# Release of the relu_out buffer, placement of relu on the scalar engine, and a two-part attention sum for the last layer

A Trainium2 kernel in raw Bass, reviewed for correctness before it was run.

## The reference

~~~python
import numpy as np
import jax
import jax.numpy as jnp
def _softmax(x, axis=-1):
    return jax.nn.softmax(x, axis=axis)
def _gelu(x):
    return jax.nn.gelu(x, approximate=True)
def _silu(x):
    return jax.nn.silu(x)
def _sigmoid(x):
    return jax.nn.sigmoid(x)
def _layernorm(x, axis=-1, eps=1e-5):
    m = jnp.mean(x, axis=axis, keepdims=True)
    v = jnp.var(x, axis=axis, keepdims=True)
    return (x - m) / jnp.sqrt(v + eps)
def _scatter_add(tgt, idx, src, axis=0):
    return tgt.at[idx].add(src)
def _segment_sum(src, seg, n):
    return jax.ops.segment_sum(src, seg, n)
kernel_name = 'mk_conv_seq_d1_conv_nchw128_b465c2'
def setup_inputs(seed: int = 0):
    np.random.seed(seed)
    _w = jnp.asarray
    def _rec_inputs():
        import jax
        import jax.numpy as jnp
        _gk = jax.random.key(seed)
        x = -0.0005153 + 1.001 * jax.random.normal(jax.random.fold_in(_gk, 1), (32, 128, 28, 28), jnp.float32)
        return x
    x = _rec_inputs()
    def _L0_conv_setup():
        import jax, jax.numpy as jnp
        from jax import lax
        import numpy as np
        B, C, H, W, L = (32, 128, 28, 28, 8)
        HID = C
        R = C // 4
        def _lin(x, w, b):
            return x @ w.T + b
        def _cell(x, w1, b1, w2, b2):
            return _lin(jax.nn.relu(_lin(x, w1, b1)), w2, b2)
        def _dsu(inp, hx, cx, p):
            gates = _cell(inp, p['ih_w1'], p['ih_b1'], p['ih_w2'], p['ih_b2']) + _cell(hx, p['hh_w1'], p['hh_b1'], p['hh_w2'], p['hh_b2'])
            i_g, f_g, c_g = jnp.split(gates, 3, axis=-1)
            ncx = jax.nn.sigmoid(f_g) * cx + jax.nn.sigmoid(i_g) * jnp.tanh(c_g)
            nhx = jax.nn.sigmoid(ncx)
            return (nhx, ncx)
        def _attention(x, k, v):
            q = x.mean((-2, -1))
            if k is None:
                return (x, q[:, None, :], x[:, None])
            scores = jnp.einsum('bc,btc->bt', q, k) / jnp.sqrt(jnp.float32(q.shape[-1]))
            w = jax.nn.softmax(scores, axis=-1)
            ctx = jnp.einsum('bt,btchw->bchw', w, v)
            xo = x + ctx
            return (xo, jnp.concatenate([k, q[:, None, :]], axis=1), jnp.concatenate([v, xo[:, None]], axis=1))
        key = jax.random.key(seed)
        ks = jax.random.split(key, 8)
        rn = lambda k, sh, s: jax.random.normal(k, sh, dtype=jnp.float32) * s
        return {'x': jax.random.normal(ks[0], (B, C, H, W), dtype=jnp.float32), 'conv_w': rn(ks[1], (L, C, C, 3, 3), 0.02), 'conv_b': jnp.zeros((L, C), jnp.float32), 'ih_w1': rn(ks[2], (R, C), 0.05), 'ih_b1': jnp.zeros((R,), jnp.float32), 'ih_w2': rn(ks[3], (3 * HID, R), 0.05), 'ih_b2': jnp.zeros((3 * HID,), jnp.float32), 'hh_w1': rn(ks[4], (R, HID), 0.05), 'hh_b1': jnp.zeros((R,), jnp.float32), 'hh_w2': rn(ks[5], (3 * HID, R), 0.05), 'hh_b2': jnp.zeros((3 * HID,), jnp.float32)}
    _L0_conv_all = _L0_conv_setup()
    _L0_conv_in = {k: v for k, v in _L0_conv_all.items() if k in ('conv_w', 'conv_b', 'ih_w1', 'ih_b1', 'ih_w2', 'ih_b2', 'hh_w1', 'hh_b1', 'hh_w2', 'hh_b2', )}
    del _L0_conv_all
    return {
        "x": x,
        "L0_conv_conv_w": _L0_conv_in["conv_w"],
        "L0_conv_conv_b": _L0_conv_in["conv_b"],
        "L0_conv_ih_w1": _L0_conv_in["ih_w1"],
        "L0_conv_ih_b1": _L0_conv_in["ih_b1"],
        "L0_conv_ih_w2": _L0_conv_in["ih_w2"],
        "L0_conv_ih_b2": _L0_conv_in["ih_b2"],
        "L0_conv_hh_w1": _L0_conv_in["hh_w1"],
        "L0_conv_hh_b1": _L0_conv_in["hh_b1"],
        "L0_conv_hh_w2": _L0_conv_in["hh_w2"],
        "L0_conv_hh_b2": _L0_conv_in["hh_b2"],
    }
def reference(x, L0_conv_conv_w, L0_conv_conv_b, L0_conv_ih_w1, L0_conv_ih_b1, L0_conv_ih_w2, L0_conv_ih_b2, L0_conv_hh_w1, L0_conv_hh_b1, L0_conv_hh_w2, L0_conv_hh_b2):
    import jax
    import jax.numpy as jnp
    def _L0_conv_ref(x, conv_w, conv_b, ih_w1, ih_b1, ih_w2, ih_b2, hh_w1, hh_b1, hh_w2, hh_b2):
        import jax, jax.numpy as jnp
        from jax import lax
        import numpy as np
        B, C, H, W, L = (32, 128, 28, 28, 8)
        HID = C
        R = C // 4
        def _lin(x, w, b):
            return x @ w.T + b
        def _cell(x, w1, b1, w2, b2):
            return _lin(jax.nn.relu(_lin(x, w1, b1)), w2, b2)
        def _dsu(inp, hx, cx, p):
            gates = _cell(inp, p['ih_w1'], p['ih_b1'], p['ih_w2'], p['ih_b2']) + _cell(hx, p['hh_w1'], p['hh_b1'], p['hh_w2'], p['hh_b2'])
            i_g, f_g, c_g = jnp.split(gates, 3, axis=-1)
            ncx = jax.nn.sigmoid(f_g) * cx + jax.nn.sigmoid(i_g) * jnp.tanh(c_g)
            nhx = jax.nn.sigmoid(ncx)
            return (nhx, ncx)
        def _attention(x, k, v):
            q = x.mean((-2, -1))
            if k is None:
                return (x, q[:, None, :], x[:, None])
            scores = jnp.einsum('bc,btc->bt', q, k) / jnp.sqrt(jnp.float32(q.shape[-1]))
            w = jax.nn.softmax(scores, axis=-1)
            ctx = jnp.einsum('bt,btchw->bchw', w, v)
            xo = x + ctx
            return (xo, jnp.concatenate([k, q[:, None, :]], axis=1), jnp.concatenate([v, xo[:, None]], axis=1))
        p = dict(ih_w1=ih_w1, ih_b1=ih_b1, ih_w2=ih_w2, ih_b2=ih_b2, hh_w1=hh_w1, hh_b1=hh_b1, hh_w2=hh_w2, hh_b2=hh_b2)
        dn = ('NCHW', 'OIHW', 'NCHW')
        b = x.shape[0]
        k = v = None
        ht = jnp.zeros((1, b, HID), x.dtype)
        ct = jnp.zeros((1, b, HID), x.dtype)
        for idx in range(L):
            x = jax.nn.relu(lax.conv_general_dilated(x, conv_w[idx], (1, 1), 'SAME', dimension_numbers=dn) + conv_b[idx][None, :, None, None])
            seq = x.mean((-2, -1))
            nh, nc = _dsu(seq, ht[0], ct[0], p)
            ht, ct = (nh[None], nc[None])
            h_in, c_in = (ht[-1], ct[-1])
            if idx != 0:
                hx, cx = (h_in[0], c_in[0])
                kh, _ = _dsu(k, hx, cx, p)
                k = k * kh
                pooled = v.mean((-2, -1))
                vh, _ = _dsu(pooled, hx, cx, p)
                v = v * vh[..., None, None]
            x, k, v = _attention(x, k, v)
        return x
    def _gn(v, G=32, eps=1e-5):
        B_, C_, H_, W_ = v.shape
        g = v.reshape(B_, G, C_ // G, H_, W_)
        m = jnp.mean(g, axis=(2, 3, 4), keepdims=True)
        s = jnp.var(g, axis=(2, 3, 4), keepdims=True)
        return ((g - m) / jnp.sqrt(s + eps)).reshape(v.shape)
    def _ln_c(v, eps=1e-6):
        m = jnp.mean(v, axis=1, keepdims=True)
        s = jnp.var(v, axis=1, keepdims=True)
        return (v - m) / jnp.sqrt(s + eps)
    def _ln_t(v, eps=1e-5):
        m = jnp.mean(v, axis=-1, keepdims=True)
        s = jnp.var(v, axis=-1, keepdims=True)
        return (v - m) / jnp.sqrt(s + eps)
    def _to_tokens(v):
        B_, C_, H_, W_ = v.shape
        return v.reshape(B_, C_, H_ * W_).transpose(0, 2, 1)
    def _from_tokens(t, like):
        B_, C_, H_, W_ = like.shape
        return t.transpose(0, 2, 1).reshape(B_, C_, H_, W_)
    x = _L0_conv_ref(x, L0_conv_conv_w, L0_conv_conv_b, L0_conv_ih_w1, L0_conv_ih_b1, L0_conv_ih_w2, L0_conv_ih_b2, L0_conv_hh_w1, L0_conv_hh_b1, L0_conv_hh_w2, L0_conv_hh_b2)
    return x
_drawn_inputs = setup_inputs
def setup_inputs(seed=0):
    import zlib
    import numpy as np
    out = dict(_drawn_inputs(seed))
    spreads = {'L0_conv_conv_b': (0.0, 0.1),
     'L0_conv_ih_b1': (0.0, 0.8),
     'L0_conv_ih_b2': (0.0, 0.1),
     'L0_conv_hh_b1': (0.0, 0.8),
     'L0_conv_hh_b2': (0.0, 0.1)}
    factors = {'L0_conv_ih_w1': 8.0, 'L0_conv_ih_w2': 8.0, 'L0_conv_hh_w1': 3.311, 'L0_conv_hh_w2': 2.828}
    for name, (base, spread) in spreads.items():
        noise = np.random.default_rng([zlib.crc32(name.encode()), seed]).standard_normal(out[name].shape)
        drawn = base * np.exp(spread * noise) if base else spread * noise
        out[name] = jnp.asarray(drawn.astype(out[name].dtype))
    for name, factor in factors.items():
        out[name] = (out[name] * factor).astype(out[name].dtype)
    return out
~~~

## The kernel before

This version passed the check below.

Parts that the change does not touch are left out, as marked.

~~~python
import concourse.bass as bass
from concourse import mybir
from contextlib import ExitStack
B, C, H, W, L, R = 32, 128, 28, 28, 8, 32
PIX = H * W
HALF = W // 2
ROW = W + 2
STAGES = 4
ITERS = B + STAGES - 1
LOOP_FROM, LOOP_TO = STAGES + 1, B - 1
TAPS = 9
TERMS = 4
PAIRWISE = (0, 2)
GATES = 3
KW = 2 * R + 2
KEEP = [STAGES + 1 - min(t, 1) - t // 2 for t in range(L - 1)]
CUTS_DIRECT, CUTS_PAIRS = (3, 15, 48), (3, 15, 33)
SLOTS = 2 * STAGES
class Task:
    def __init__(self, i, half, stage):
        self.i, self.half, self.stage = i, half, stage
        self.layer = 2 * stage + half
        self.looped = not isinstance(i, int)
        self.gate_image = not self.looped and i == stage
        self.exists = self.looped or 0 <= i - stage < B
    def back(self, k):
        place = STAGES * self.half + self.stage - k
        return Task(self.i + place // SLOTS, place % SLOTS // STAGES, place % STAGES)
def slots_of(i):
    return [Task(i, half, stage) for half in range(2) for stage in range(STAGES)]
def tasks_of(i):
    return [t for t in slots_of(i) if t.exists]
def existing(task):
    return task if task.exists and (task.looped or 0 <= task.i < ITERS) else None
def before(task, weight):
    if task.looped or task.i >= LOOP_FROM:
        total = sum(weight(t) for i in range(LOOP_FROM) for t in tasks_of(i))
        if task.looped:
            total = total + (task.i - LOOP_FROM) * sum(weight(t) for t in tasks_of(LOOP_FROM))
        else:
            total += sum(weight(t) for i in range(LOOP_FROM, task.i) for t in tasks_of(i))
    else:
        total = sum(weight(t) for i in range(task.i) for t in tasks_of(i))
    for t in slots_of(task.i):
        if t.half == task.half and t.stage == task.stage:
            break
        if t.exists:
            total = total + weight(t)
    return total
def number(task):
    return before(task, lambda t: 1)
def attending(task):
    return before(task, lambda t: int(t.layer > 0))
def made_before(task, own):
    return 1 + before(task, lambda t: own(t) + int(starts_image(t))) + int(starts_image(task))
def feeding(task):
    return made_before(task, lambda t: int(t.layer < L - 1))
def forming(task):
    return made_before(task, lambda t: int(feeds_pairs(t)))
def starts_image(task):
    if task.half == 0 or (not task.looped and task.i + 1 >= B):
        return False
    return task.stage == 0
def prepared_in(slot):
    if slot.looped or slot.i >= STAGES - 1:
        return ()
    if slot.stage == STAGES - 1:
        return (2 * slot.i + 2 + slot.half,)
    return (1,) if (slot.i, slot.half, slot.stage) == (0, 0, 1) else ()
def pairwise(task):
    return int(task.stage in PAIRWISE)
def feeds_pairs(task):
    return task.layer < L - 1 and (task.layer + 1) // 2 in PAIRWISE
def banks_of(task):
    return (0, 1) if pairwise(task) else (2,)
def own_passes(prev):
    if prev is None or not prev.gate_image:
        return []
    return [("seq", prev)] + ([("upd", prev)] if prev.layer else [])
def ahead_pass(slot):
    nxt = existing(slot.back(-1))
    if nxt is not None and nxt.layer and not nxt.gate_image:
        return "upd", nxt
    return None
def pass_table():
    table, count, per_loop, loop_base = {}, 0, 0, 0
    for i in range(ITERS):
        if i == LOOP_FROM:
            loop_base = count
        for slot in slots_of(i):
            ahead = ahead_pass(slot)
            for kind, of in own_passes(existing(slot.back(1))) + ([ahead] if ahead else []):
                table[kind, of.i, of.half, of.stage] = count
                count += 1
# ... lines 95 to 97 left out
PASSES, LOOP_BASE, PER_LOOP = pass_table()
def pass_number(kind, task):
    if not task.looped:
        return PASSES[kind, task.i, task.half, task.stage]
    first = PASSES[kind, LOOP_FROM, task.half, task.stage]
    return first + (task.i - LOOP_FROM) * PER_LOOP
def dve_links(t):
    return 2 * t.layer
def conv_seq_kernel(nc, x, conv_w, conv_b, ih_w1, ih_b1, ih_w2, ih_b2, hh_w1, hh_b1, hh_w2, hh_b2, out):
    f32, f32r = mybir.dt.float32, mybir.dt.float32r
    ALU, ACT, AX = mybir.AluOpType, mybir.ActivationFunctionType, mybir.AxisListType
    with ExitStack() as ctx:
        def sb(name, shape, dt=f32):
            return ctx.enter_context(nc.sbuf_tensor(name, shape, dt))
        def ps(name):
            return ctx.enter_context(nc.psum_tensor(name, [128, 2, 512], f32))
        def sem(name):
            return ctx.enter_context(nc.semaphore(name))
# ... lines 116 to 120 left out
        op_hi = [sb(f"op_hi{b}", [128, TERMS, H, HALF] if b in PAIRWISE else [128, H, ROW], f32r)
                 for b in range(STAGES)]
        op_lo = [sb(f"op_lo{b}", [128, TERMS, H, HALF] if b in PAIRWISE else [128, H, ROW], f32r)
                 for b in range(STAGES)]
        terms = sb("terms", [128, TERMS, H, HALF])
        m1 = sb("m1", [128, H * HALF])
        hist_all = sb("hist_all", [128, sum(KEEP), PIX])
        hist = [hist_all[:, sum(KEEP[:t]):sum(KEEP[:t + 1])].rearrange("p s (h w) -> p s h w", h=H)
                for t in range(L - 1)]
        scratch = hist_all[:, sum(KEEP[:4]):sum(KEEP)].rearrange("p s n -> p (s n)")
# ... lines 131 to 136 left out
        w2_raw = scratch[:, at + 256:at + 256 + GATES * 2 * R].rearrange("p (g r) -> p g r", g=GATES)
        assert at + 256 + GATES * 2 * R <= KEEP[4] * PIX and 2 * C * TAPS <= (KEEP[5] + KEEP[6]) * PIX
        w_raw = scratch[:, KEEP[4] * PIX:KEEP[4] * PIX + 2 * C * TAPS].rearrange("p (b n) -> p b n", b=2)
        relu_out = sb("relu_out", [128, 2, H, W])
        x_in = sb("x_in", [128, PIX])
        x_out = sb("x_out", [128, PIX])
        state = sb("state", [128, STAGES, 3, L])
        pix_sum = sb("pix_sum", [128, 2, 1])
        query = sb("query", [128, 2, 1])
# ... lines 146 to 149 left out
        inv_sum = sb("inv_sum", [128, 2, 1])
        factors = sb("factors", [128, 2, L])
        pooled_terms = sb("pooled_terms", [128, 2, L])
        pooled = sb("pooled", [128, 2, 1])
# ... lines 154 to 168 left out
        SEQ = 15
# ... lines 170 to 203 left out
        pooled_ready = sem("pooled_ready")
        attended = sem("attended")
        state_ready = sem("state_ready")
        link = sem("link")
        hid_mm = sem("hid_mm")
        hid_relu = sem("hid_relu")
# ... lines 210 to 217 left out
        hh_mm = sem("hh_mm")
        hh_relu = sem("hh_relu")
        out_stored = sem("out_stored")
        block = ctx.enter_context(nc.Block())
        def lane(task):
            return (task.i - task.stage) % STAGES
        def slot_of(task, t):
            return (task.i - task.stage) % KEEP[t] if KEEP[t] > 1 else 0
        def two(task):
            return task.stage % 2
        def apart(eng, task):
            if task.looped:
                eng.wait_ge(consts_loaded, 16 * 9)
        def parities(ap):
            return ap.rearrange("p h (q j) -> p q h j", q=2)
        def walk(body, eng):
            for i in range(LOOP_FROM):
                for slot in slots_of(i):
                    body(slot)
            with eng.Fori(LOOP_FROM, LOOP_TO) as i:
                for slot in slots_of(i):
                    body(slot)
            for i in range(LOOP_TO, ITERS):
                for slot in slots_of(i):
                    body(slot)
            for slot in slots_of(ITERS)[:3]:
                body(slot)
        def pair_rows(l):
            return 3 * sum(k // 2 in PAIRWISE for k in range(l))
        def own_operand(t):
            return feeding(t), (t.layer + 1) // 2
        def image_operand(i):
            return feeding(Task(i - 1, 1, 0)) - 1 if not isinstance(i, int) or i else 0
        def image_terms(i):
            return forming(Task(i - 1, 1, 0)) - 1 if not isinstance(i, int) or i else 0
        def last_reader(stage, i, half):
            if half:
                return Task(i, 0, stage)
            if isinstance(i, int) and not 0 <= i - 1 - stage:
                return None
            return Task(i - 1, 1, stage)
        def wait_buffer_free(eng, stage, i, half):
            reader = last_reader(stage, i, half)
            if reader is not None:
                eng.wait_ge(conv_done, number(reader) + 1)
        @block.sync
        def _(sp):
            sp.dma_start(x_in[:, :], x[0].rearrange("c h w -> c (h w)")).then_inc(x_loaded, 16)
            sp.dma_start(w_raw[:, 0, :], conv_w[0].rearrange("o i a b -> o (i a b)")).then_inc(w_loaded[0], 16)
            sp.dma_start(w_raw[:, 1, :], conv_w[1].rearrange("o i a b -> o (i a b)")).then_inc(w_loaded[1], 16)
            loads = 0
            for dst, src in (
                (w1_raw[0:R, :], ih_w1), (w1_raw[R:2 * R, :], hh_w1),
                (w2_raw[:, :, 0:R], ih_w2.rearrange("(g c) r -> c g r", g=GATES)),
                (w2_raw[:, :, R:2 * R], hh_w2.rearrange("(g c) r -> c g r", g=GATES)),
# ... lines 273 to 277 left out
            ):
                sp.dma_start(dst, src).then_inc(consts_loaded, 16)
                loads += 1
            assert loads == 9
            def iteration(i):
                if not isinstance(i, int) or i + 1 < B:
                    sp.wait_ge(operand_ready, image_operand(i) + 1)
                    sp.dma_start(x_in[:, :], x[i + 1].rearrange("c h w -> c (h w)")).then_inc(x_loaded, 16)
                if isinstance(i, int) and i < STAGES - 1:
                    for l in (2 * i + 2, 2 * i + 3):
                        sp.wait_ge(w_transposed, 3 * (l - 1))
                        sp.dma_start(w_raw[:, l % 2, :], conv_w[l].rearrange("o i a b -> o (i a b)")).then_inc(
                            w_loaded[l % 2], 16)
                if not isinstance(i, int) or i >= STAGES - 1:
                    sp.wait_ge(attended, attending(Task(i, 1, STAGES - 1)) + 1)
                    sp.dma_start(out[i - (STAGES - 1)].rearrange("c h w -> c (h w)"), x_out[:, :]).then_inc(
                        out_stored, 16)
            for i in range(LOOP_FROM):
                iteration(i)
            with sp.Fori(LOOP_FROM, LOOP_TO) as i:
                iteration(i)
            for i in range(LOOP_TO, ITERS):
                iteration(i)
            sp.wait_ge(out_stored, 16 * B)
        @block.tensor
        def _(pe):
# ... lines 304 to 311 left out
            def prepare(l, slot):
                pe.wait_ge(w_loaded[l % 2], 16 * (l // 2 + 1))
                if slot is not None and number(slot):
                    pe.wait_ge(relu_done, number(slot))
                raw = w_raw[:, l % 2, :].rearrange("o (i k) -> o k i", k=TAPS)
                for r in range(3):
# ... lines 318 to 323 left out
                    last.then_inc(w_transposed, 1)
            def wait_bank_free(t, part):
                pair, u = banks_of(t)[part], t.back(1)
                if pair == 2 and not t.looped and t.i < STAGES:
                    pe.wait_ge(w_lo_done, 3 * min(L, 2 * t.i + 2 + t.half))
                while pair not in banks_of(u) or not u.exists:
                    if not u.looped and u.i < 0:
                        return
                    u = u.back(1)
                if not pairwise(u):
                    pe.wait_ge(relu_done, number(u) + 1)
                elif banks_of(u).index(pair) == 0:
                    pe.wait_ge(pair_taken, before(u, pairwise) + 1)
                else:
                    pe.wait_ge(sums_ready, before(u, pairwise) + 1)
            def conv(t, first, end):
                if first == end:
                    return
                l, at = t.layer, 0
                hi, lo = op_hi[t.stage], op_lo[t.stage]
                if first == 0:
                    pe.wait_ge(operand_ready, number(t) + 1)
                    wait_bank_free(t, 0)
                splits = ((w_hi[l], hi), (w_hi[l], lo), (w_lo[l], hi))
                for m in range(TERMS) if pairwise(t) else ():
                    for row in (1, 0, 2):
                        o0, o1 = max(0, 1 - row), H - max(0, row - 1)
                        for w, operand in splits:
                            if first <= at < end:
                                if at == 18:
                                    wait_bank_free(t, 1)
# ... lines 355 to 360 left out
                            at += 1
                for row in () if pairwise(t) else (1, 0, 2):
                    o0, o1 = max(0, 1 - row), H - max(0, row - 1)
                    for col in range(3):
                        starts = ((HALF + 1, 0), (1, HALF + 1), (HALF + 2, 1))[col]
                        for w, operand in splits:
                            for q in range(2):
                                if first <= at < end:
                                    mm = nc.tensor.matmul(
                                        conv_ps[banks_of(t)[0]][:, q, o0 * HALF:o1 * HALF], w[:, 3 * row + col, :],
# ... lines 371 to 408 left out
            def step(slot):
# ... lines 410 to 417 left out
                if ahead and not own:
                    gate_first(*ahead)
                if cur is not None:
                    conv(cur, cuts[0], cuts[1])
                if prev2 is not None and prev2.layer:
                    scores(prev2)
                if ahead and not own:
                    gate_second(*ahead)
                if cur is not None:
                    conv(cur, cuts[1], cuts[2])
                for kind, t in own:
                    gate_first(kind, t)
                    gate_second(kind, t)
                    if kind == "seq":
                        hidden_state(t.layer + 1)
                if ahead and own:
                    gate_first(*ahead)
                    gate_second(*ahead)
                if cur is not None:
                    conv(cur, cuts[2], end)
                for l in prepared_in(slot):
                    prepare(l, slot)
            pe.wait_ge(setup_copied, 4)
            pe.wait_ge(consts_set, 6)
            hidden_state(0)
            prepare(0, None)
            walk(step, pe)
        @block.scalar
        def _(act):
# ... lines 447 to 481 left out
            def gate_tanh(kind, t):
                d, cols = pass_number(kind, t), cols_of(kind, t)
                act.wait_ge(gates_mm, d + 1)
                if t.looped or d >= 1:
                    act.wait_ge(pass_done, d)
                nc.scalar.activation(gate_t[:, :, cols], gate_ps[:, :, cols], ACT.Tanh).then_inc(gates_tanh, 1)
# ... lines 488 to 491 left out
            def exponentials(t):
                act.wait_ge(max_ready, attending(t) + 1)
                nc.scalar.activation(weights[:, two(t), 0:t.layer], score_ps[:, 0:t.layer], ACT.Exp,
                                     bias=neg_max[:, two(t), :],
# ... lines 496 to 505 left out
            def split_image(i):
                n = image_operand(i)
                act.wait_ge(x_loaded, 16 * i + 16)
                if not isinstance(i, int) or i:
                    act.wait_ge(operand_ready, n)
                rows = x_in[:, :].rearrange("p (h w) -> p h w", h=H)
                edges(rows[:, :, 1:2], rows[:, :, W - 2:W - 1])
                split_terms(image_terms(i), 0, i, 0)
            def split(t):
                n, stage = own_operand(t)
                apart(act, t)
                if t.layer:
                    act.wait_ge(attended, attending(t) + 1)
                else:
                    act.wait_ge(relu_done, number(t) + 1)
                src = hist[t.layer][:, slot_of(t, t.layer) if not t.looped else
                                    (t.i - t.stage + 2 * KEEP[t.layer]) % KEEP[t.layer]]
                i, half = (t.i, 1) if t.half == 0 else (t.i + 1, 0)
                if feeds_pairs(t):
                    act.wait_ge(operand_ready, n)
                    edges(src[:, :, 0:1], src[:, :, W - 1:W])
                    split_terms(forming(t), stage, i, half)
                else:
                    wait_buffer_free(act, stage, i, half)
                    nc.scalar.activation(op_hi[stage][:, :, 1:W + 1], src, ACT.Copy).then_inc(hi_ready, 1)
            def take_m1(t):
                act.wait_ge(first_pair_done, before(t, pairwise) + 1)
                nc.scalar.activation(m1[:, :], conv_ps[banks_of(t)[0]][:, 0, 0:H * HALF], ACT.Copy).then_inc(
                    m1_ready, 1)
            def relu(t):
                n = number(t)
                if t.layer == 0:
                    apart(act, t)
                if pairwise(t):
                    act.wait_ge(sums_ready, before(t, pairwise) + 1)
                    src = parities(relu_out[:, two(t)])
                else:
                    act.wait_ge(conv_done, n + 1)
                    src = conv_ps[banks_of(t)[0]][:, :, 0:H * HALF].rearrange("p q (h j) -> p q h j", h=H)
                if t.looped or number(t.back(1)):
                    act.wait_ge(query_ready, number(t.back(1)))
                if t.looped or attending(t.back(1)):
                    act.wait_ge(attended, attending(t.back(1)))
                dst = hist[0][:, slot_of(t, 0)] if t.layer == 0 else relu_out[:, two(t)]
                nc.scalar.activation(parities(dst), src, ACT.Relu, bias=conv_bias[:, t.layer:t.layer + 1],
                                     accum_out=pix_sum[:, two(t), :]).then_inc(relu_done, 1)
            def step(slot):
                cur, prev, prev2, prev3 = (existing(slot.back(k)) for k in range(4))
                own, ahead = own_passes(prev), ahead_pass(slot)
                if ahead and not own:
                    gate_hidden(*ahead)
                if prev3 is not None:
                    if starts_image(prev3):
                        split_image(prev3.i + 1)
                    if prev3.layer < L - 1:
                        split(prev3)
                if ahead and not own:
                    gate_tanh(*ahead)
                if prev is not None:
                    relu(prev)
                if prev2 is not None and prev2.layer:
                    exponentials(prev2)
                if ahead and not own:
                    gate_cell(*ahead)
                for kind, t in own:
                    gate_hidden(kind, t)
                    gate_tanh(kind, t)
                    gate_cell(kind, t)
                    if kind == "seq":
                        hidden_state(t.layer + 1)
                if ahead and own:
                    gate_hidden(*ahead)
                    gate_tanh(*ahead)
                    gate_cell(*ahead)
                if cur is not None and pairwise(cur):
                    take_m1(cur)
                for l in prepared_in(slot):
                    prepare(l)
            act.wait_ge(consts_loaded, 16 * 9)
            act.wait_ge(consts_set, 6)
            hidden_state(0)
            prepare(0)
            split_image(0)
            walk(step, act)
        @block.vector
        def _(dve):
            nc.vector.memset(score_ones[:, :], float(C) ** -0.5).then_inc(consts_set, 1)
            for b in sorted(set(range(STAGES)) - set(PAIRWISE)):
                for op in (op_hi[b], op_lo[b]):
                    last = nc.vector.memset(op[:, :, 0:ROW:ROW - 1].bitcast(f32), 0.0)
            last.then_inc(consts_set, 1)
            nc.vector.memset(hidden[2 * R:KW, :, :], 1.0).then_inc(consts_set, 1)
            dve.wait_ge(consts_loaded, 16 * 9)
            nc.vector.tensor_scalar(w2[2 * R:KW, 0:256], w2[2 * R:KW, 0:256], 0.5, None, ALU.mult).then_inc(
                consts_set, 1)
            def prepare(l):
                for r in range(3):
                    n = 3 * l + r
                    if l // 2 in PAIRWISE:
                        g = pair_rows(l) + r
                        dve.wait_ge(w_gathered, g + 1)
                        nc.vector.tensor_tensor(outer, gathered[:, 2, :], gathered[:, 3, :], ALU.add)
                        nc.vector.tensor_scalar(half_middle, middle, 0.5, None, ALU.mult).then_inc(prep_link, 1)
                        dve.wait_ge(prep_link, g + 1)
                        nc.vector.scalar_tensor_tensor(gathered[:, 0, :], outer, 0.5, half_middle,
                                                       ALU.mult, ALU.add)
# ... lines 612 to 614 left out
                    else:
                        src = prep_ps[:, n % 2, 0:384].rearrange("p (k o) -> p k o", k=3)
                        rows = slice(3 * r, 3 * r + 3)
                    dve.wait_ge(w_hi_done, n + 1)
                    nc.vector.tensor_tensor(w_lo[l][:, rows, :], src, w_hi[l][:, rows, :].bitcast(f32),
                                            ALU.subtract).then_inc(w_lo_done, 1)
            def form(n, odd, even):
                if not isinstance(n, int) or n:
                    dve.wait_ge(operand_ready, n)
                nc.vector.tensor_tensor(terms[:, 0], even, odd, ALU.add)
                nc.vector.tensor_tensor(terms[:, 1], odd, even, ALU.subtract)
                nc.vector.tensor_tensor(terms[:, 2, :, 0:HALF - 1], even[:, :, 1:HALF], even[:, :, 0:HALF - 1],
                                        ALU.subtract)
                nc.vector.tensor_tensor(terms[:, 3, :, 1:HALF], odd[:, :, 0:HALF - 1], odd[:, :, 1:HALF],
                                        ALU.subtract).then_inc(terms_ready, 1)
            def form_image(i):
                dve.wait_ge(x_loaded, 16 * i + 16)
                rows = x_in[:, :].rearrange("p (h w) -> p h w", h=H)
                form(image_operand(i), rows[:, :, 1:W:2], rows[:, :, 0:W:2])
            def rest_terms(n, stage):
                dve.wait_ge(hi_ready, n + 1)
                nc.vector.tensor_tensor(op_lo[stage][:, :, :, :], terms[:, :, :, :],
                                        op_hi[stage][:, :, :, :].bitcast(f32),
                                        ALU.subtract).then_inc(operand_ready, 1)
            def rest(t):
                if t.layer == L - 1:
                    return
                n, stage = own_operand(t)
                if feeds_pairs(t):
                    rest_terms(n, stage)
                    return
                dve.wait_ge(hi_ready, n + 1)
                nc.vector.tensor_tensor(op_lo[stage][:, :, 1:W + 1], hist[t.layer][:, slot_of(t, t.layer)],
                                        op_hi[stage][:, :, 1:W + 1].bitcast(f32), ALU.subtract).then_inc(
                    operand_ready, 1)
            def gather(t):
                w, (first, second) = before(t, pairwise), banks_of(t)
                sums = parities(relu_out[:, two(t)])
                if t.looped or attending(t.back(1)):
                    dve.wait_ge(attended, attending(t.back(1)))
                dve.wait_ge(m1_ready, w + 1)
                m1_rows, m2_rows = (ap.rearrange("p (h j) -> p h j", h=H)
                                    for ap in (m1[:, :], conv_ps[first][:, 1, 0:H * HALF]))
                nc.vector.tensor_tensor(sums[:, 0], m1_rows, m2_rows, ALU.subtract)
                nc.vector.tensor_tensor(sums[:, 1], m1_rows, m2_rows, ALU.add).then_inc(pair_taken, 1)
                dve.wait_ge(pair_taken, w + 1)
                dve.wait_ge(conv_done, number(t) + 1)
                nc.vector.tensor_tensor(sums, sums,
                                        conv_ps[second][:, :, 0:H * HALF].rearrange("p q (h j) -> p q h j", h=H),
                                        ALU.add).then_inc(sums_ready, 1)
            def make_query(t):
                n, b = number(t), two(t)
                dve.wait_ge(relu_done, n + 1)
                if t.looped or number(t.back(1)):
                    dve.wait_ge(state_ready, number(t.back(1)))
                nc.vector.tensor_scalar(query[:, b, :], pix_sum[:, b, :], 1.0 / PIX, None, ALU.mult).then_inc(
                    query_ready, 1)
            def multiply_keys(t):
                n, b = number(t), two(t)
                dve.wait_ge(query_ready, n + 1)
                dve.wait_ge(pass_done, pass_number("upd", t) + 1)
                nc.vector.tensor_scalar(products[:, b, 0:t.layer], state[:, lane(t), 0, 0:t.layer], query[:, b, :],
                                        None, ALU.mult).then_inc(products_ready, 1)
            def maximum(t):
                b = two(t)
                dve.wait_ge(scores_ready, attending(t) + 1)
                nc.vector.tensor_reduce(neg_max[:, b, :], score_ps[:, 0:t.layer], AX.X, ALU.max,
                                        negate=True).then_inc(max_ready, 1)
            def invert_sum(t):
                b = two(t)
                dve.wait_ge(exp_ready, attending(t) + 1)
                nc.vector.reciprocal(inv_sum[:, b, :], weight_sum[:, b, :]).then_inc(link, 1)
            def make_factors(t):
                l, b = t.layer, two(t)
                dve.wait_ge(link, before(t, dve_links) + 1)
                nc.vector.scalar_tensor_tensor(factors[:, b, 0:l], weights[:, b, 0:l], inv_sum[:, b, :],
                                               state[:, lane(t), 2, 0:l], ALU.mult, ALU.mult).then_inc(link, 1)
                nc.vector.scalar_tensor_tensor(pooled_terms[:, b, 0:l], weights[:, b, 0:l], inv_sum[:, b, :],
                                               state[:, lane(t), 1, 0:l], ALU.mult, ALU.mult,
                                               accum_out=pooled[:, b, :]).then_inc(pooled_ready, 1)
            def attend(t):
                l, b, links = t.layer, two(t), before(t, dve_links)
                dve.wait_ge(link, links + 2)
                for u in range(l):
                    for q in range(2):
                        part = slice(q * HALF, (q + 1) * HALF)
                        acc = relu_out[:, b, :, part] if l == L - 1 else hist[l][:, slot_of(t, l), :, part]
                        dst = acc
                        if u:
                            dve.wait_ge(link, links + 1 + 2 * u + q)
                        if l == L - 1 and u == l - 1:
                            if q == 0 and (t.looped or t.i >= STAGES):
                                dve.wait_ge(out_stored, 16 * (t.i - STAGES + 1))
                            dst = x_out[:, 1 - q:PIX:2].rearrange("p (h j) -> p h j", h=H)
                        ins = nc.vector.scalar_tensor_tensor(
                            dst, hist[u][:, slot_of(t, u), :, part], factors[:, b, u:u + 1],
                            relu_out[:, b, :, part] if u == 0 else acc, ALU.mult, ALU.add)
                        if u < l - 1:
                            ins.then_inc(link, 1)
                        elif q:
                            ins.then_inc(attended, 1)
            def step(slot):
                prev, prev2, prev3 = (existing(slot.back(k)) for k in range(1, 4))
                attends = prev2 is not None and prev2.layer > 0
                if prev is not None and pairwise(prev):
                    gather(prev)
                if attends:
                    maximum(prev2)
                if prev3 is not None:
                    if starts_image(prev3):
                        rest_terms(image_operand(prev3.i + 1), 0)
                    rest(prev3)
                if prev is not None:
                    make_query(prev)
                if attends:
                    invert_sum(prev2)
                if prev is not None and prev.layer:
                    multiply_keys(prev)
                if attends:
                    make_factors(prev2)
                    attend(prev2)
                if prev2 is not None:
                    if starts_image(prev2):
                        form_image(prev2.i + 1)
                    if feeds_pairs(prev2):
                        if attends:
                            dve.wait_ge(attended, attending(prev2) + 1)
                        out_rows = hist[prev2.layer][:, slot_of(prev2, prev2.layer)]
                        form(own_operand(prev2)[0], out_rows[:, :, 0:HALF], out_rows[:, :, HALF:W])
                for l in prepared_in(slot):
                    prepare(l)
            prepare(0)
            form_image(0)
            rest_terms(0, 0)
            walk(step, dve)
        @block.gpsimd
        def _(pool):
            nc.gpsimd.memset(identity[:, :], 0.0).then_inc(ident_set, 1)
            pool.wait_ge(ident_set, 1)
            nc.gpsimd.affine_select(out=identity[:, :], in_=identity[:, :], compare_op=ALU.not_equal, fill=1.0,
                                    base=0, pattern=[[-1, 128]], channel_multiplier=1).then_inc(ident_set, 1)
            nc.gpsimd.memset(ones16[:, :], 1.0).then_inc(consts_set, 1)
            nc.gpsimd.memset(old_cell[:, 0:1], 0.0).then_inc(consts_set, 1)
            nc.gpsimd.memset(h_wide[:, :], 0.0).then_inc(h_ready, 1)
            def gate_pass(kind, t):
                d, l = pass_number(kind, t), t.layer
                m = l if kind == "seq" else l + 1
                cols = slice(SEQ, SEQ + 1) if kind == "seq" else slice(0, 2 * l)
                pool.wait_ge(gates_tanh, d + 1)
                nc.gpsimd.tensor_tensor(take[:, cols], gate_t[:, 0, cols], gate_t[:, 2, cols], ALU.mult).then_inc(
                    pool_link, 1)
                nc.gpsimd.tensor_scalar(forget[:, cols], gate_t[:, 1, cols], 1.0, old_cell[:, m:m + 1],
                                        ALU.add, ALU.mult)
                pool.wait_ge(pool_link, 2 * d + 1)
                nc.gpsimd.tensor_tensor(taken[:, cols], take[:, cols], gate_t[:, 2, cols], ALU.add).then_inc(
                    pool_link, 1)
                pool.wait_ge(pool_link, 2 * d + 2)
# ... lines 772 to 779 left out
                if kind == "seq":
                    nc.gpsimd.tensor_scalar(h_wide[:, :], ones16[:, :], factor[:, cols], None,
                                            ALU.mult).then_inc(h_ready, 1)
                    nc.gpsimd.tensor_scalar(old_cell[:, m + 1:m + 2], cell[:, cols], 0.5, None,
                                            ALU.mult).then_inc(pass_done, 1)
                else:
# ... lines 786 to 790 left out
            def append(t):
# ... lines 792 to 797 left out
                if l:
                    apart(pool, t)
                    pool.wait_ge(pooled_ready, attending(t) + 1)
                    nc.gpsimd.tensor_tensor(mine[:, 1, l:l + 1], pooled[:, b, :], query[:, b, :],
                                            ALU.add).then_inc(state_ready, 1)
                else:
                    nc.gpsimd.tensor_copy(mine[:, 1, l:l + 1], query[:, b, :]).then_inc(state_ready, 1)
            def step(slot):
                for kind, t in own_passes(existing(slot.back(1))):
                    gate_pass(kind, t)
                ahead = ahead_pass(slot)
                if ahead:
                    gate_pass(*ahead)
                if existing(slot.back(2)) is not None:
                    append(slot.back(2))
            walk(step, pool)
INPUTS = ["x", "L0_conv_conv_w", "L0_conv_conv_b", "L0_conv_ih_w1", "L0_conv_ih_b1", "L0_conv_ih_w2",
          "L0_conv_ih_b2", "L0_conv_hh_w1", "L0_conv_hh_b1", "L0_conv_hh_w2", "L0_conv_hh_b2"]
def kernel(**inputs):
# ... lines 817 to 822 left out
    for name in INPUTS:
        a = np.ascontiguousarray(inputs[name])
        arrays["in_" + name] = a
        args.append(nc.dram_tensor("in_" + name, a.shape, mb.dt.from_np(a.dtype), kind="ExternalInput").ap())
    args.append(nc.dram_tensor("out_0", (B, C, H, W), mb.dt.float32, kind="ExternalOutput").ap())
# ... lines 828 to 830 left out
~~~

## The change

The change lets the next task's activation reuse `relu_out` as soon as the attention sum has read it, at its first history term, instead of after the whole sum. To allow this, the last layer accumulates directly in `x_out`, so `relu_out` is read only at `u == 0`. The last layer's sum is also cut after `LAST_STEPS` terms, and the rest is deferred to the next slot, whose `prev2` is the light layer 0. On the scalar engine, `relu` of the directly convolved stages moves ahead of the operand split so that its PSUM bank is freed sooner.

~~~diff
--- before.py
+++ after.py
@@ -14,8 +14,9 @@
 GATES = 3
 KW = 2 * R + 2
 KEEP = [STAGES + 1 - min(t, 1) - t // 2 for t in range(L - 1)]
 CUTS_DIRECT, CUTS_PAIRS = (3, 15, 48), (3, 15, 33)
+LAST_STEPS = 3
 SLOTS = 2 * STAGES
 class Task:
     def __init__(self, i, half, stage):
         self.i, self.half, self.stage = i, half, stage
@@ -241,8 +242,14 @@
                 for slot in slots_of(i):
                     body(slot)
             for slot in slots_of(ITERS)[:3]:
                 body(slot)
+        def wait_relu_out_free(eng, t):
+            u = existing(t.back(2))
+            if u is not None and u.layer == 1:
+                eng.wait_ge(attended, attending(u) + 1)
+            elif u is not None and u.layer:
+                eng.wait_ge(link, before(u, dve_links) + 4)
         def pair_rows(l):
             return 3 * sum(k // 2 in PAIRWISE for k in range(l))
         def own_operand(t):
             return feeding(t), (t.layer + 1) // 2
@@ -543,26 +550,28 @@
                     act.wait_ge(conv_done, n + 1)
                     src = conv_ps[banks_of(t)[0]][:, :, 0:H * HALF].rearrange("p q (h j) -> p q h j", h=H)
                 if t.looped or number(t.back(1)):
                     act.wait_ge(query_ready, number(t.back(1)))
-                if t.looped or attending(t.back(1)):
-                    act.wait_ge(attended, attending(t.back(1)))
+                if not pairwise(t):
+                    wait_relu_out_free(act, t)
                 dst = hist[0][:, slot_of(t, 0)] if t.layer == 0 else relu_out[:, two(t)]
                 nc.scalar.activation(parities(dst), src, ACT.Relu, bias=conv_bias[:, t.layer:t.layer + 1],
                                      accum_out=pix_sum[:, two(t), :]).then_inc(relu_done, 1)
             def step(slot):
                 cur, prev, prev2, prev3 = (existing(slot.back(k)) for k in range(4))
                 own, ahead = own_passes(prev), ahead_pass(slot)
                 if ahead and not own:
                     gate_hidden(*ahead)
+                if prev is not None and not pairwise(prev):
+                    relu(prev)
                 if prev3 is not None:
                     if starts_image(prev3):
                         split_image(prev3.i + 1)
                     if prev3.layer < L - 1:
                         split(prev3)
                 if ahead and not own:
                     gate_tanh(*ahead)
-                if prev is not None:
+                if prev is not None and pairwise(prev):
                     relu(prev)
                 if prev2 is not None and prev2.layer:
                     exponentials(prev2)
                 if ahead and not own:
@@ -649,10 +658,9 @@
                     operand_ready, 1)
             def gather(t):
                 w, (first, second) = before(t, pairwise), banks_of(t)
                 sums = parities(relu_out[:, two(t)])
-                if t.looped or attending(t.back(1)):
-                    dve.wait_ge(attended, attending(t.back(1)))
+                wait_relu_out_free(dve, t)
                 dve.wait_ge(m1_ready, w + 1)
                 m1_rows, m2_rows = (ap.rearrange("p (h j) -> p h j", h=H)
                                     for ap in (m1[:, :], conv_ps[first][:, 1, 0:H * HALF]))
                 nc.vector.tensor_tensor(sums[:, 0], m1_rows, m2_rows, ALU.subtract)
@@ -691,24 +699,25 @@
                                                state[:, lane(t), 2, 0:l], ALU.mult, ALU.mult).then_inc(link, 1)
                 nc.vector.scalar_tensor_tensor(pooled_terms[:, b, 0:l], weights[:, b, 0:l], inv_sum[:, b, :],
                                                state[:, lane(t), 1, 0:l], ALU.mult, ALU.mult,
                                                accum_out=pooled[:, b, :]).then_inc(pooled_ready, 1)
-            def attend(t):
+            def attend(t, first, end):
                 l, b, links = t.layer, two(t), before(t, dve_links)
-                dve.wait_ge(link, links + 2)
-                for u in range(l):
+                if first == 0:
+                    dve.wait_ge(link, links + 2)
+                    if l == L - 1 and (t.looped or t.i >= STAGES):
+                        dve.wait_ge(out_stored, 16 * (t.i - STAGES + 1))
+                for u in range(first, end):
                     for q in range(2):
                         part = slice(q * HALF, (q + 1) * HALF)
-                        acc = relu_out[:, b, :, part] if l == L - 1 else hist[l][:, slot_of(t, l), :, part]
-                        dst = acc
+                        if l == L - 1:
+                            acc = x_out[:, 1 - q:PIX:2].rearrange("p (h j) -> p h j", h=H)
+                        else:
+                            acc = hist[l][:, slot_of(t, l), :, part]
                         if u:
                             dve.wait_ge(link, links + 1 + 2 * u + q)
-                        if l == L - 1 and u == l - 1:
-                            if q == 0 and (t.looped or t.i >= STAGES):
-                                dve.wait_ge(out_stored, 16 * (t.i - STAGES + 1))
-                            dst = x_out[:, 1 - q:PIX:2].rearrange("p (h j) -> p h j", h=H)
                         ins = nc.vector.scalar_tensor_tensor(
-                            dst, hist[u][:, slot_of(t, u), :, part], factors[:, b, u:u + 1],
+                            acc, hist[u][:, slot_of(t, u), :, part], factors[:, b, u:u + 1],
                             relu_out[:, b, :, part] if u == 0 else acc, ALU.mult, ALU.add)
                         if u < l - 1:
                             ins.then_inc(link, 1)
                         elif q:
@@ -731,17 +740,19 @@
                 if prev is not None and prev.layer:
                     multiply_keys(prev)
                 if attends:
                     make_factors(prev2)
-                    attend(prev2)
+                    attend(prev2, 0, LAST_STEPS if prev2.layer == L - 1 else prev2.layer)
                 if prev2 is not None:
                     if starts_image(prev2):
                         form_image(prev2.i + 1)
                     if feeds_pairs(prev2):
                         if attends:
                             dve.wait_ge(attended, attending(prev2) + 1)
                         out_rows = hist[prev2.layer][:, slot_of(prev2, prev2.layer)]
                         form(own_operand(prev2)[0], out_rows[:, :, 0:HALF], out_rows[:, :, HALF:W])
+                if prev3 is not None and prev3.layer == L - 1:
+                    attend(prev3, LAST_STEPS, prev3.layer)
                 for l in prepared_in(slot):
                     prepare(l)
             prepare(0)
             form_image(0)
~~~

## The check

The check is the build for the chip, then a run in the instruction-level simulator with its race detector on. The run must end, and the outputs must be finite and agree with the reference within bounds. The ways it can end:

A. it passes
B. a data race: two accesses to the same memory (SBUF, PSUM or DRAM) that nothing orders, a PSUM bank conflict among them
C. a semaphore race: a wait that different increments can meet, or an increment or clear that is not ordered with a wait and can change what the wait sees
D. deadlock or hang: instructions wait on each other for ever, whether the build finds the cycle, the simulator stops, or the run times out
E. NaN or inf turns up in an output or on the way
F. wrong values: finite, but they differ from the reference by more than the check allows
G. a read of memory that was never written or still holds another tile's data, or an access out of bounds
H. the build refuses the kernel: no space, an operand or instruction that the hardware rules do not allow, or a check of the builder such as low-precision accumulation
I. the chip stops the program with an error

## The review, before the run

**Link counts.** A task of layer l adds one in `invert_sum`, one in `make_factors` and 2(l-1) in `attend`, which is 2l and matches `dve_links`. Base+4 is therefore `u=0, q=1`, the last read of `relu_out` for l >= 2. Layer 1 has only two links and correctly uses `attended`.

Layer 7 gives 2+6 links in its first slot and 6 in the next. In that next slot `prev2` is layer 0, which adds no link and no `attended`. Order and values hold. The three slots after the last iteration reach the final `attend(prev3, 3, 7)`.

**x_out.** The `out_stored` wait of 16*(i-3) now precedes the first write. The store it needs was released by the previous layer 7, so there is no cycle. Each parity's in-place sum waits on its own link. The stride-2 views are disjoint.

**Delayed reads of hist[3..6] and factors[:,1].** The next writers are attends and `make_factors` in later DVE slots, behind link waits. Even `hist[6]`, with one slot, is rewritten only at slot (i,1,1). Safe.

**hist[0] written by ACT.** The layer 0 `relu` no longer waits on `attended`. It does wait on `sums_ready` from a `gather` that follows every older read on the DVE. Safe.

**Earlier relu.** It needs `conv_done` of slot s-1 and `attend` of s-3, which runs in DVE slot s-1. Neither needs ACT's split in slot s. No deadlock. `relu_done` keeps its order.

**relu_out[:,0], stages 0 and 2.** `gather` and `attend` share the DVE. `make_query` has already waited for ACT's relu. Where `t.back(2)` is missing, `m1_ready` follows ACT's split of the older user, which waited on `attended` (for layer 0, on `relu_done`). Safe.

**relu_out[:,1], stages 1 and 3.** ACT writes it and the DVE reads it. In steady state `wait_relu_out_free` covers this. The helper, however, looks only at `existing(t.back(2))` and does nothing when that slot is empty. It does not search for the real previous user, as `wait_bank_free` does. While filling and draining, that user is `t.back(4)`:

- Fill: the older user is layer 2 or 3. ACT's `split` waited on its `attended`. Safe.
- (33,1,3) and (34,1,3): the older user is layer 6. `split` covers it.
- (33,0,3): the older user is layer 7 at (32,1,3), which has no split. ACT's relu of (33,0,2) first waited on `sums_ready` from a later DVE gather. Safe.
- (34,0,3): the older user is layer 7 at (33,1,3). Slots (34,0,0) to (34,0,2) are all empty, so neither a gather nor a split intervenes, and `u` is `None`.

What remains for (34,0,3):

- `query_ready >= number((34,0,2))` = 254. This covers the query of (33,1,3), which the DVE makes one slot before its attend.
- `conv_done`. That convolution needs `operand_ready` from `rest((33,1,2))`. In DVE slot (34,0,1) `rest(prev3)` is issued before `invert_sum`, `make_factors` and `attend(prev2, 0, 3)`.
- The gate pass can order ACT through Pool after `pooled_ready`, which is the end of `make_factors`. The two `u=0` reads come after that.

The only later DVE signals are `link` and `attended`. In this stretch they reach the DVE, SP's store and, through `out_stored`, the DVE again. None reaches ACT, PE or Pool before this relu.

ACT's write of `relu_out[:, 1]` for (34,0,3) and the DVE's `u == 0` reads for (33,1,3) are therefore unordered. The removed `act.wait_ge(attended, attending(t.back(1)))` ordered them, because its count skipped empty slots. The Trainium skill's "Trainium Architecture — The Big Picture" says engines synchronise only through semaphores.

In time, the convolution probably keeps the two accesses apart, so the values would likely be right. A detector that follows ordering should still report the pair. The elided lines hold gate, score and preparation code and are unlikely to wait on `link` or `attended`.

Least trusted: the `None` case of `wait_relu_out_free` in the drain.

A 0.20, B 0.70, C 0.02, D 0.03, E 0.01, F 0.02, G 0.01, H 0.01, I 0.00

Forecast: B.

## The result

The version failed with a data race.

~~~text
RaceCondition: Single-core race (core 0)
WRITE(relu_out) without proper synchronization with prior op READ(relu_out) which is DVE instruction #4347, but this WRITE is only synchronized with DVE instructions through #4346.
Prior Instruction I-7589 : DVE TensorScalarPtr wait:S[out_stored]>=480 out=[dt.float32@x_out_set+1:[[784, 128], [2, 392]]] in=[dt.float32@hist_all_set:[[15680, 128], [28, 28], [1, 14]], dt.float32@factors_set+8:[[16, 128], [1, 1]], dt.float32@relu_out_set+784:[[1568, 128], [28, 28], [1, 14]]] op0=AluOpType.mult reverse0=False op1=AluOpType.add reverse1=False apply_transpose=False is_tensor_scalar_addr=False is_scalar_tensor_tensor=True is_tensor_tensor_scan=False negate_second_output=False  update:S[link]++1
Current Instruction I-5013 : ACT Activation wait:S[query_ready]>=254 out=[dt.float32@relu_out_set+784:[[1568, 128], [14, 2], [28, 28], [1, 14]], dt.float32@pix_sum_set+1:[[2, 128], [1, 1]]] in=[dt.float32@conv_ps2_set:[[1024, 128], [512, 2], [1, 392]], dt.float32@conv_bias_set+6:[[8, 128], [1, 1]], 1, 0] func=ActivationFunctionType.Relu  update:S[relu_done]++1
~~~

## The repair

A later version passed the same check. Against the failing version:

~~~diff
--- before.py
+++ after.py
@@ -238,22 +238,26 @@
             with eng.Fori(LOOP_FROM, LOOP_TO) as i:
                 for slot in slots_of(i):
                     body(slot)
             for i in range(LOOP_TO, ITERS):
                 for slot in slots_of(i):
                     body(slot)
             for slot in slots_of(ITERS)[:3]:
                 body(slot)
         def wait_relu_out_free(eng, t):
-            u = existing(t.back(2))
-            if u is not None and u.layer == 1:
+            u = t.back(2)
+            while not u.exists and u.i >= 0:
+                u = u.back(2)
+            if not u.exists:
+                return
+            if u.layer == 1:
                 eng.wait_ge(attended, attending(u) + 1)
-            elif u is not None and u.layer:
+            elif u.layer:
                 eng.wait_ge(link, before(u, dve_links) + 4)
         def pair_rows(l):
             return 3 * sum(k // 2 in PAIRWISE for k in range(l))
         def own_operand(t):
             return feeding(t), (t.layer + 1) // 2
         def image_operand(i):
             return feeding(Task(i - 1, 1, 0)) - 1 if not isinstance(i, int) or i else 0
         def image_terms(i):
             return forming(Task(i - 1, 1, 0)) - 1 if not isinstance(i, int) or i else 0
~~~

## Why

**The two accesses.** The prior instruction waits for `out_stored` >= 480, which is 16*30. In `attend`, `16 * (t.i - STAGES + 1)` gives 480 for `t.i` = 33, so this is the last layer's task (33,1,3).

Its output starts at `x_out_set+1` with step 2, which is `x_out[:, 1 - q:PIX:2]` with q = 0. Its factor is `factors_set+8`, buffer 1 and u = 0. It reads `relu_out_set+784`, buffer 1.

The current instruction is ACT's `relu` with `conv_bias_set+6`, layer 6, and `query_ready` >= 254. Of 256 tasks, (34,0,3) has number 254 and (34,1,3) has 255. `number(t.back(1))` for (34,0,3) counts the tasks before the empty slot (34,0,2), which is 254. So this is `relu` of (34,0,3), and it writes buffer 1.

**The cause.** The change replaced `act.wait_ge(attended, attending(t.back(1)))` by `wait_relu_out_free(act, t)`, whose first line is `u = existing(t.back(2))`. For (34,0,3), `t.back(2)` is (34,0,1). Its image would be 33, and B is 32, so `existing` returns `None` and no wait is issued.

The true previous user of buffer 1 is two slots further back. From place 3, `back(4)` gives place -1, which is (33,1,3). The old wait covered it because `attending` counts only existing tasks, so empty slots could not hide one.

**What still ordered ACT.** `query_ready` >= 254 is met by `make_query` of (33,1,3), in DVE slot (34,0,0). The convolution needs `rest` of (33,1,2), issued in DVE slot (34,0,1) before that slot's `attend(prev2, ...)`.

The tool finds ACT synchronised through DVE #4346, one short of the read at #4347. That is the instruction just before the first `attend` operation: the second operation of `make_factors`, or the wait after it if waits are numbered. An order through `pooled_ready` and Pool would explain the former, but part of that path is in lines left out. The second read, u = 0 and q = 1, comes later still and is equally uncovered.

**The repair.** These lines remove the fault:

`while not u.exists and u.i >= 0:`
`u = u.back(2)`

For (34,0,3) the walk goes from (34,0,1) to (33,1,3), which exists and has layer 7. ACT then waits for `link` >= `before(u, dve_links) + 4`. The task's first four `link` increments are `invert_sum`, the first operation of `make_factors`, and u = 0 with q = 0 and q = 1. The count is thus reached only when both reads of `relu_out` are done.

This is a real ordering on the reader's own completions, so it cures the fault. `if not u.exists:` with `return` serves the start, where no earlier user exists. The two layer tests are unchanged in meaning. The repair touches neither the earlier `relu`, nor the split `attend`, nor the direct accumulation in `x_out`. All three passed with it.

**Not settled.** The tool message names one pair. That the other tasks with an empty `t.back(2)` are ordered through `split` or a later gather is reasoned from the code. Whether the simulated values would have been right without the detector is not shown.

## On a chip

It could do harm: nothing holds ACT's write of `relu_out` behind the DVE's reads, and if it came first, the last layer would add the wrong residual for image 30, with no error raised. This rests on the code and on the Trainium skill's "Trainium Architecture — The Big Picture", which says that engines run in parallel and synchronise only through semaphores. Whether the convolution's time would in practice keep the two apart is not shown.

## The review in hindsight

The review was right in letter and in place: it named the write for (34,0,3) against the `u == 0` reads for (33,1,3), exactly the pair the tool printed.

The deciding step was to ask who the previous user of the buffer is when `t.back(2)` is an empty slot, and to set the helper beside `wait_bank_free`, which walks back over such slots. The review then took each such task in turn and closed all but one by a `split` or a later gather. For the remaining one it followed each wait to the last DVE instruction it covers. Its estimate that the ordering reaches "the end of `make_factors`" agrees with the tool's #4346 against #4347.

The remark that "the convolution probably keeps the two accesses apart" was not worked out in numbers, but the forecast did not rest on it.

## What to carry to other kernels

When a wait on a running count is replaced by a wait on one named earlier task, check the first and last trips, where that task may not exist. Here the count that skips empty slots still covered the real previous user of the buffer; a fixed distance back whose `None` case issues no wait covers nothing on those trips. Walk back to the last task that really used the buffer, and wait on a count that this task's last read raises, for a value that cannot be reached before that read. A steady loop with the right order says nothing about the drain.
